# A change to a kernel

A Trainium2 kernel in Tile for eight cores. Each change is traced through the code before it is run; then its result is given, and at the end why.

## The inputs

From the reference program:

~~~python
kernel_name = 'mk_seq_preln_d1_jaxref_r8_99ad74'
_drawn_inputs = setup_float32
def setup_float32(seed: int=0):
    np.random.seed(seed)
    _w = jnp.asarray
    def _L0_attn_setup():
        import jax, jax.numpy as jnp
        import numpy as np
        import math
        HIDDEN = 512
        NUM_HEADS = 32
        HEAD_DIM = HIDDEN // NUM_HEADS
        SCALE = 1.0 / HEAD_DIM
        def _alibi_slopes(n_heads: int) -> np.ndarray:
            cp2 = 2 ** math.floor(math.log2(n_heads))
            base = 2 ** (-2 ** (-(math.log2(cp2) - 3)))
            slopes = base ** np.arange(1, cp2 + 1, dtype=np.float32)
            if cp2 != n_heads:
                extra_base = 2 ** (-2 ** (-(math.log2(2 * cp2) - 3)))
                n_rem = min(cp2, n_heads - cp2)
                extra = extra_base ** np.arange(1, 1 + 2 * n_rem, 2, dtype=np.float32)
                slopes = np.concatenate([slopes, extra])
            return slopes.astype(np.float32)
        key = jax.random.key(0)
        k1, k2, k3, k4, k5 = jax.random.split(key, 5)
        B, S = (2, 256)
        return {'hidden_states': jax.random.normal(k1, (B, S, HIDDEN), dtype=jnp.float32), 'w_attn': jax.random.normal(k2, (HIDDEN, 3 * HIDDEN), dtype=jnp.float32) * 0.02, 'b_attn': jnp.zeros((3 * HIDDEN,), dtype=jnp.float32), 'w_proj': jax.random.normal(k3, (HIDDEN, HIDDEN), dtype=jnp.float32) * 0.02, 'b_proj': jnp.zeros((HIDDEN,), dtype=jnp.float32)}
    _L0_attn_in = _L0_attn_setup()
    def _L0_ffn_setup():
        import jax, jax.numpy as jnp
        import numpy as np
        HIDDEN = 512
        INTER = 1376
        key = jax.random.key(0)
        k0, k1, k2, k3 = jax.random.split(key, 4)
        scale_h = 1.0 / np.sqrt(HIDDEN)
        scale_i = 1.0 / np.sqrt(INTER)
        return {'x': jax.random.normal(k0, (4, 32, HIDDEN), dtype=jnp.float32), 'w_gate': jax.random.normal(k1, (INTER, HIDDEN), dtype=jnp.float32) * scale_h, 'w_up': jax.random.normal(k2, (INTER, HIDDEN), dtype=jnp.float32) * scale_h, 'w_down': jax.random.normal(k3, (HIDDEN, INTER), dtype=jnp.float32) * scale_i}
    _L0_ffn_in = _L0_ffn_setup()
    _d = {'L0_attn_hidden_states': _L0_attn_in['hidden_states'], 'L0_attn_w_attn': _L0_attn_in['w_attn'], 'L0_attn_b_attn': _L0_attn_in['b_attn'], 'L0_attn_w_proj': _L0_attn_in['w_proj'], 'L0_attn_b_proj': _L0_attn_in['b_proj'], 'L0_ffn_w_gate': _L0_ffn_in['w_gate'], 'L0_ffn_w_up': _L0_ffn_in['w_up'], 'L0_ffn_w_down': _L0_ffn_in['w_down']}
    _x0 = _d['L0_attn_hidden_states']
    _d['L0_attn_hidden_states'] = jax.random.normal(jax.random.fold_in(jax.random.key(0), 1), (4, 512, 512), dtype=_x0.dtype)
    del _x0
    return _d
def setup_float32(seed=0):
    import zlib
    import numpy as np
    out = dict(_drawn_inputs(seed))
    spreads = {'L0_attn_b_attn': (0.0, 0.1), 'L0_attn_b_proj': (0.0, 0.1)}
    factors = {}
    for name, (base, spread) in spreads.items():
        noise = np.random.default_rng([zlib.crc32(name.encode()), seed]).standard_normal(out[name].shape)
        drawn = base * np.exp(spread * noise) if base else spread * noise
        out[name] = jnp.asarray(drawn.astype(out[name].dtype))
    for name, factor in factors.items():
        out[name] = (out[name] * factor).astype(out[name].dtype)
    return out
def setup_inputs():
    return {k: jnp.asarray(v).astype(jnp.bfloat16) for k, v in setup_float32(0).items()}
~~~

## The kernel

This version passes the check below.

~~~python
import numpy as np
import ml_dtypes
import concourse.bass as bass
import concourse.tile as tile
from concourse import mybir
from concourse.kernels.custom_comms.operand import get_peer_info
from concourse.libnrt import PhysicalAddress, logical_to_physical_core_id
F32 = mybir.dt.float32
BF16 = mybir.dt.bfloat16
ACT = mybir.ActivationFunctionType
ALU = mybir.AluOpType
PSUM = bass.MemoryType.PSUM
ENG = mybir.EngineType
S, H, NH, HD, P = 512, 512, 32, 16, 128
NL = 16
NIT = 11
VC = 17
LIMIT = 15.0
WIDE = range(6, 20)
EPS = 1e-5
GROUP = [list(range(8))]
UNITS = (
    (("full", 0, 0), ("last", 0, 1), ("full", 1, 0)),
    (("full", 0, 0), ("full", 0, 1), ("full", 0, 2), ("last", 0, 3), ("full", 1, 2), ("full", 1, 0), ("full", 1, 1)),
)
def input_shard_spec():
    batch = ("core_a", "core_b")
    return {
        "L0_attn_hidden_states": (batch, None, None),
        "L0_ffn_w_gate": (None, batch),
        "L0_ffn_w_up": (None, batch),
        "L0_ffn_w_down": (batch, None),
    }
def _slopes():
    return ((2.0 ** (-0.25)) ** np.arange(1, NH + 1, dtype=np.float64)).reshape(2, 1, NL)
def _decay_table():
    sl = _slopes()
    p = np.arange(P).reshape(1, P, 1)
    lift = np.maximum(0.0, 127.0 * sl - 43.0)
    tab = np.ones((2, P, 6, NL))
    tab[1, :32, 5, :] = 0.0
    tab[:, :, 0, :] = np.exp(sl * (p - 127) + lift)
    for d in range(1, 4):
        tab[:, :, d, :] = np.exp(-128.0 * d * sl)
    tab[:, :, 4, :] = sl
    return tab.astype(np.float32)
def _rel_table():
    q = np.arange(S).reshape(S, 1)
    k = np.arange(S).reshape(1, S)
    rel = np.where(k <= q, (k - q).astype(np.float64), -1e30)
    return rel.reshape(4, P, S).astype(np.float32)
def _code_tables():
    lam = 64.0
    p = np.arange(P)
    bits = np.stack([(p >> b) & 1 for b in range(7)]).astype(np.float64)
    kc = np.zeros((16, P))
    kc[0:7], kc[7:14], kc[14] = bits, 1.0 - bits, 1.0
    qc = lam * kc
    qc[14] = -7.0 * lam
    rows = np.arange(P)
    k_out = np.zeros((P, 2, 4, P))
    q_out = np.zeros((P, 2, 2, 4, P))
    for r in rows:
        k_out[r] = kc[r % 16]
        q_out[r, :, (r // 16) % 2, :, :] = qc[r % 16]
    return k_out.astype(ml_dtypes.bfloat16), q_out.astype(ml_dtypes.bfloat16)
def _head_blocks():
    m = np.zeros((P, 8), dtype=np.float32)
    for p in range(P):
        m[p, p // 16] = 1.0 / 16.0
    return m.astype(ml_dtypes.bfloat16)
def _head_masks():
    m = np.zeros((P, 2), dtype=np.float32)
    for p in range(P):
        m[p, (p // 16) % 2] = 1.0 / 16.0
    return m
def vidx(d, kt):
    return (0, 4, 7, 9)[d] + kt
def peer(arm, rank):
    dst = PhysicalAddress.from_phys(
        logical_to_physical_core_id(arm.logical - arm.logical % 8 + rank, 0), node_id=arm.pa.node_id
    )
    info = get_peer_info(arm.pa, dst)
    return {"pid": info.peer_pid, "routing_id": info.peer_routing_id, "dma_engine_mask": info.peer_dma_mask}
def lanes(arm, rank):
    return bin(peer(arm, rank)["dma_engine_mask"]).count("1")
def kernel(tc, ins, outs):
    nc = tc.nc
    out = outs[0]
    x = ins["L0_attn_hidden_states"]
    w_attn, b_attn = ins["L0_attn_w_attn"], ins["L0_attn_b_attn"]
    w_proj, b_proj = ins["L0_attn_w_proj"], ins["L0_attn_b_proj"]
    w_gate, w_up, w_down = ins["L0_ffn_w_gate"], ins["L0_ffn_w_up"], ins["L0_ffn_w_down"]
    ident_d = nc.inline_tensor(np.eye(P, dtype=np.float32).astype(ml_dtypes.bfloat16), name="identc")
    hm_d = nc.inline_tensor(_head_masks(), name="hmc")
    decay_d = nc.inline_tensor(_decay_table(), name="decayc")
    blk_d = nc.inline_tensor(_head_blocks(), name="blkc")
    rel_d = nc.inline_tensor(_rel_table(), name="relc")
    kcode, qcode = _code_tables()
    kcode_d = nc.inline_tensor(kcode, name="kcodec")
    qcode_d = nc.inline_tensor(qcode, name="qcodec")
    with (
        tc.tile_pool(name="const", bufs=1) as cp,
        tc.tile_pool(name="work", bufs=2) as wp,
        tc.tile_pool(name="prob", bufs=20) as pp,
        tc.tile_pool(name="psc", bufs=2, space=PSUM) as psc,
        tc.tile_pool(name="psa", bufs=2, space=PSUM) as psa,
        tc.tile_pool(name="psv", bufs=2, space=PSUM) as psv,
    ):
        xt = cp.tile([P, 4, H], BF16, name="xt")
        xv = x[0].rearrange("(t p) h -> t p h", p=P)
        for t in range(4):
            (nc.sync if t % 2 == 0 else nc.scalar).dma_start(out=xt[:, t, :], in_=xv[t])
        ident = cp.tile([P, P], BF16, name="ident")
        nc.scalar.dma_start(out=ident[:], in_=ident_d[:])
        mhalf = cp.tile([P, 2], F32, name="mhalf")
        nc.vector.memset(mhalf[:], -0.5)
        scr = cp.tile([P, 2], F32, name="scr")
        nc.scalar.activation(out=scr[:], in_=mhalf[:], func=ACT.Exp)
        par = nc.sync.snap(nc.sync.partition_id() % 2)
        wq = cp.tile([P, 4, 3, 2 * P], BF16, name="wq")
        wq_v = w_attn.rearrange("(k p) (j two c) -> two p k j c", p=P, j=3, two=2)
        wg_n = cp.tile([P, 6, P], BF16, name="wg_n")
        wu_n = cp.tile([P, 6, P], BF16, name="wu_n")
        wd_n = cp.tile([P, 768], BF16, name="wd_n")
        brow = cp.tile([1, 6, P], BF16, name="brow")
        wtab = cp.tile([P, 6, NL], F32, name="wtab")
        nc.sync.dma_start(
            out=brow[0:1, 0:2, :],
            in_=b_attn[0:H].rearrange("(two i c) -> two i c", two=2, i=2)[bass.ds(par, 1)],
        )
        for j in (0, 1):
            nc.sync.dma_start(out=wq[:, :, j, :], in_=wq_v[bass.ds(par, 1), :, :, j, :].squeeze(0))
        nc.scalar.dma_start(
            out=brow[0:1, 2:6, :].rearrange("p (i h) c -> p i h c", i=2),
            in_=b_attn[2 * H : 3 * H].rearrange("(h i c) -> i h c", h=2, i=2).unsqueeze(0),
        )
        hm = cp.tile([P, 2], F32, name="hm")
        nc.scalar.dma_start(out=hm[:], in_=hm_d[:])
        nc.sync.dma_start(out=wtab[:], in_=decay_d[bass.ds(par, 1)].squeeze(0))
        nc.sync.dma_start(out=wg_n[:], in_=w_gate[bass.ds(par * 608, 768), :].rearrange("(m p) h -> p m h", p=P))
        nc.sync.dma_start(out=wu_n[:], in_=w_up[bass.ds(par * 608, 768), :].rearrange("(m p) h -> p m h", p=P))
        nc.sync.dma_start(out=wq[:, :, 2, :], in_=wq_v[bass.ds(par, 1), :, :, 2, :].squeeze(0))
        nc.sync.dma_start(out=wd_n[:], in_=w_down[:, bass.ds(par * 608, 768)])
        xres = cp.tile([P, 2, H], BF16, name="xres")
        nc.sync.dma_start(
            out=xres[:], in_=x[0].rearrange("(c two p) h -> two p c h", two=2, p=P)[bass.ds(par, 1)].squeeze(0)
        )
        wpj = cp.tile([P, 4, H], BF16, name="wpj")
        nc.sync.dma_start(out=wpj[:], in_=w_proj.rearrange("(k p) h -> p k h", p=P))
        bpb = cp.tile([P, H], BF16, name="bpb")
        nc.sync.dma_start(out=bpb[:], in_=b_proj[:].unsqueeze(0).to_broadcast([P, H]))
        xb = cp.tile([P, 2, H], F32, name="xb")
        km = cp.tile([P, 2, 4, S], BF16, name="km")
        warm = cp.tile([P, 512], BF16, name="warm")
        nc.vector.memset(warm[:], 0.0)
        nc.gpsimd.memset(km[:, 1].bitcast(F32), 0.0)
        one = cp.tile([1, P], BF16, name="one")
        nc.vector.memset(one[:], 1.0)
        nc.vector.memset(km[:, 0].bitcast(F32), 0.0)
        vp = cp.tile([P, 10, NL, VC], BF16, name="vp")
        blk = cp.tile([P, 8], BF16, name="blk")
        nc.sync.dma_start(out=blk[:], in_=blk_d[:])
        wall = [cp.tile([P, 8, 768], BF16, name=f"wall{j}") for j in range(3)]
        xatt = [cp.tile([P, 2, 2, P], BF16, name=f"xatt{c}") for c in range(2)]
        yall = [cp.tile([P, 8, H], BF16, name="yall0")] + [cp.tile([P, 8, H // 2], BF16, name=f"yall1{h}") for h in range(2)]
        att = [cp.tile([P, 2, 2, P], BF16, name=f"att{c}") for c in range(2)]
        for t in yall[1:]:
            nc.gpsimd.memset(t[:].bitcast(F32), 0.0)
        def stoke(n):
            wu = psa.tile([P, 512], F32, name="wu", tag="acc")
            for _ in range(n):
                nc.tensor.matmul(wu[:], lhsT=warm[:, 0:P], rhs=warm[:], start=True, stop=True)
        xnT = cp.tile([P, 4, S], BF16, name="xnT")
        xst = cp.tile([P, 4, 2, 6], F32, name="xst")
        xmv = cp.tile([P, 4, 2], F32, name="xmv")
        xrs = cp.tile([P, 4], F32, name="xrs")
        def stats_x(tt, hf):
            cols = slice(256 * hf, 256 * hf + 256)
            nc.vector.bn_stats(out=xst[:, tt, hf, :], in_=xt[:, tt, cols])
        def aggr_x(tt):
            nc.vector.bn_aggr(out=xmv[:, tt, :], in_=xst[:, tt])
        def eps_x(t0, t1):
            nc.vector.tensor_scalar_add(out=xrs[:, t0:t1], in0=xmv[:, t0:t1, 1], scalar1=EPS)
        def rstd_x(t0, t1):
            nc.gpsimd.tensor_tensor(out=xrs[:, t0:t1], in0=xrs[:, t0:t1], in1=mhalf[:, 0 : t1 - t0], op=ALU.pow)
        xn_of = {}
        def norm_x(tt):
            xn = wp.tile([P, H], BF16, name="xn", tag="xn", bufs=4)
            nc.vector.tensor_scalar(
                out=xn[:], in0=xt[:, tt, :], scalar1=xmv[:, tt, 0:1], scalar2=xrs[:, tt : tt + 1], op0=ALU.subtract,
                op1=ALU.mult,
            )
            xn_of[tt] = xn
        def transpose_x(tts, pool, tag):
            pt = pool.tile([P, len(tts), 4, P], BF16, name="pt", tag=tag)
            for n, tt in enumerate(tts):
                for k in range(4):
                    nc.tensor.transpose(pt[:, n, k, :], xn_of[tt][:, k * P : (k + 1) * P], ident[:])
            return pt
        def transpose_copy(tts, pt, put):
            put(
                out=xnT[:, :, tts[0] * P : (tts[-1] + 1) * P].rearrange("p k (t q) -> p t k q", q=P),
                in_=pt[:],
            )
        qm = cp.tile([P, 2, 2, S], BF16, name="qm")
        kT = cp.tile([P, 2, S], BF16, name="kT")
        peak = cp.tile([P, 2, 2, 2], F32, name="peak")
        def spread(i, u, eng):
            toks = slice(256 * u, 256 * u + 256)
            for g in range(4):
                rows = slice(32 * g, 32 * g + 32)
                eng.tensor_copy(out=km[rows, i, g, toks], in_=kT[rows, i, toks])
        bcol = cp.tile([P, 8], F32, name="bcol")
        def bias_columns():
            pb = psa.tile([P, 6], F32, name="pbc", tag="acc")
            for n in range(6):
                nc.tensor.matmul(pb[:, n : n + 1], lhsT=brow[0:1, n, :], rhs=one[:, 0:1], start=True, stop=True)
            nc.scalar.copy(out=bcol[:, 0:6], in_=pb[:])
            nc.scalar.activation(out=bcol[:, 6:8], in_=pb[:, 0:2], func=ACT.Abs)
        acc = {}
        def proj(j, u, i):
            dst = acc[j, u, i] = (psv, psa)[j].tile([P, 256], F32, name="pqk", tag=("pv", "acc")[j])
            toks = slice(256 * u, 256 * u + 256)
            for k in range(4):
                nc.tensor.matmul(
                    dst[:], lhsT=wq[:, k, j, i * P : (i + 1) * P], rhs=xnT[:, k, toks], start=k == 0, stop=k == 3
                )
        def k_store(u, i):
            nc.scalar.copy(out=kT[:, i, 256 * u : 256 * u + 256], in_=acc[1, u, i][:])
        def q_store(u, i):
            pq = acc[0, u, i]
            nc.vector.scalar_tensor_tensor(
                out=qm[:, i, :, 256 * u : 256 * u + 256],
                in0=pq[:].unsqueeze(1).to_broadcast([P, 2, 256]),
                scalar=bcol[:, i : i + 1],
                in1=hm[:].unsqueeze(2).to_broadcast([P, 2, 256]),
                op0=ALU.add,
                op1=ALU.mult,
            )
        qb = cp.tile([P, 2, 2], F32, name="qb")
        def q_store_scalar(u, i):
            for h in range(2):
                nc.scalar.activation(
                    out=qm[:, i, h, 256 * u : 256 * u + 256], in_=acc[0, u, i][:], func=ACT.Identity,
                    bias=qb[:, i, h : h + 1], scale=hm[:, h : h + 1],
                )
        def q_peak(u, i):
            nc.vector.tensor_reduce(
                out=peak[:, u, 0, i : i + 1], in_=acc[0, u, i][:], axis=mybir.AxisListType.X, op=ALU.max,
                apply_absolute_value=True,
            )
        def k_peak(u, i):
            nc.vector.tensor_reduce(
                out=peak[:, u, 1, i : i + 1], in_=acc[1, u, i][:], axis=mybir.AxisListType.X, op=ALU.max,
                apply_absolute_value=True,
            )
        def k_peak_stored(u):
            nc.vector.tensor_reduce(
                out=peak[:, u, 1, :], in_=kT[:, :, 256 * u : 256 * u + 256], axis=mybir.AxisListType.X, op=ALU.max,
                apply_absolute_value=True,
            )
        prod = cp.tile([P, 2, 2], BF16, name="prod")
        def bound_products():
            top = cp.tile([P, 2], F32, name="top")
            nc.vector.tensor_tensor(
                out=peak[:, :, 0, :], in0=peak[:, :, 0, :], in1=bcol[:, 6:8].unsqueeze(1).to_broadcast([P, 2, 2]),
                op=ALU.add,
            )
            nc.vector.tensor_tensor(out=top[:], in0=peak[:, 0, 1, :], in1=peak[:, 1, 1, :], op=ALU.max)
            nc.vector.tensor_tensor(
                out=prod[:], in0=peak[:, :, 0, :], in1=top[:].unsqueeze(1).to_broadcast([P, 2, 2]), op=ALU.mult
            )
        def bound_flag():
            okf = cp.tile([1, 33], F32, name="okf")
            oki = cp.tile([1, 1], mybir.dt.int32, name="oki")
            pb = psv.tile([1, 32], F32, name="pb", tag="pv")
            for n in range(4):
                nc.tensor.matmul(
                    pb[:, 8 * n : 8 * n + 8], lhsT=prod[:, n // 2, n % 2 : n % 2 + 1], rhs=blk[:], start=True, stop=True
                )
            nc.vector.tensor_scalar(
                out=okf[:, 0:32], in0=pb[:], scalar1=LIMIT, scalar2=1.0, op0=ALU.is_le, op1=ALU.min, accum_out=okf[:, 32:33]
            )
            nc.vector.tensor_copy(out=oki[:], in_=okf[:, 32:33])
            return oki
        def v_proj(kt, pool, tag):
            pv = pool.tile([P, 2 * P], F32, name="pvp", tag=tag)
            for k in range(4):
                nc.tensor.matmul(
                    pv[:], lhsT=xnT[:, k, kt * P : (kt + 1) * P], rhs=wq[:, k, 2, :], start=k == 0, stop=k == 3
                )
            return pv
        def v_store(kt, pv):
            nc.vector.tensor_tensor(
                out=vp[:, vidx(0, kt), :, 0:16],
                in0=pv[:].rearrange("p (h d) -> p h d", h=NL),
                in1=wtab[:, 0, :].unsqueeze(2).to_broadcast([P, NL, 16]),
                op=ALU.mult,
            )
        def v_scale(d, kt):
            nc.gpsimd.tensor_tensor(
                out=vp[:, vidx(d, kt), :, :],
                in0=vp[:, vidx(0, kt), :, :],
                in1=wtab[:, d, :].unsqueeze(2).to_broadcast([P, NL, VC]),
                op=ALU.mult,
            )
        mine = [cp.tile([P, 768], BF16, name=f"mine{j}") for j in range(3)]
        def weight_prep(j, pool, tag):
            src = (wg_n, wu_n, wd_n)[j]
            pt = pool.tile([P, 6, P], BF16, name="wt", tag=tag)
            for m in range(6):
                blk = src[:, m, :] if j < 2 else src[:, m * P : (m + 1) * P]
                nc.tensor.transpose(pt[:, m, :], blk, ident[:])
            return pt
        def weight_copy(j, pt):
            lo = 0
            if j == 2:
                lo = 1
                nc.vector.tensor_scalar(
                    out=mine[2][:, 0:P], in0=pt[:, 0, :], scalar1=wtab[:, 5, 0:1], scalar2=None, op0=ALU.mult
                )
            nc.vector.tensor_copy(out=mine[j][:, lo * P :], in_=pt[:, lo:, :].rearrange("p m q -> p (m q)"))
        def weight_send(cc, j):
            dst, sem = wall[j], cc.sems[(0, 1, 15)[j]]
            inc = cc.remote_dma_broadcast_einops(
                dst[:], mine[j][:], remote_sem=sem, repeat="R p f -> S p R f", local_sem=cc.sems[(8, 9, 16)[j]]
            )
            cc.wait_inc(sem, inc, acquire=[dst[:]])
        def scores(c, kind, i, kt, gp, wide):
            sc = psc.tile([P, 2, 512], F32, name="sc", tag="sc")
            parts = [(i, 2 * c, 2, 0)] if kind == "full" else [(0, kt, 1, 0), (1, kt, 1, 256)]
            for ii, t, n, o in parts:
                for g in range(2):
                    rg = 2 * gp + g
                    cols = slice(kt * P, (kt + 1) * P)
                    rows = slice(0, P) if wide else slice(32 * rg, 32 * rg + 32)
                    nc.tensor.matmul(
                        sc[:, g, o : o + 256 * n],
                        lhsT=km[:, ii, rg, cols] if wide else kT[rows, ii, cols],
                        rhs=qm[rows, ii, :, t * P : (t + n) * P],
                        start=True,
                        stop=True,
                    )
            return sc
        def prob(c, kind, i, kt, gp, sc):
            pt = pp.tile([P, 2, 2, 2, P], BF16, name="pt", tag="pt")
            nc.scalar.activation(out=pt[:].rearrange("p g t h q -> p (g t h q)"), in_=sc[:].rearrange("p g f -> p (g f)"), func=ACT.Exp)
            if kt >= 2 * c:
                dg = pt[:].rearrange("p g h t q -> p (g h) t q")[:, :, 0, :] if kind == "full" else pt[:].rearrange("p g i h q -> p (g i h) q")
                nc.gpsimd.affine_select(
                    out=dg, in_=dg, pattern=[[0, dg.shape[1]], [1, P]], compare_op=ALU.is_ge, fill=0.0, base=0,
                    channel_multiplier=-1,
                )
            return pt
        pvt = {}
        seen = {}
        def attend(c, kind, i, kt, gp, pt):
            total = (2 * c + 1) * 16 + 8
            parts = [(i, 2 * c, 0), (i, 2 * c + 1, 1)] if kind == "full" else [(0, kt, 0), (1, kt, 1)]
            for ii, t, s in parts:
                if (c, ii) not in pvt:
                    pvt[c, ii] = psv.tile([P, 2, 8, VC], F32, name="pv", tag="pv")
                    seen[c, ii] = 0
                for g in range(2):
                    for hh in range(2):
                        h = 2 * (2 * gp + g) + hh
                        n = seen[c, ii] = seen[c, ii] + 1
                        nc.tensor.matmul(
                            pvt[c, ii][:, t - 2 * c, h, :],
                            lhsT=pt[:, g, hh, s, :] if kind == "full" else pt[:, g, s, hh, :],
                            rhs=vp[:, vidx(t - kt, kt), 8 * ii + h, :],
                            start=n == 1,
                            stop=n == total,
                        )
                if seen[c, ii] == total and c == 1:
                    normalize(c, ii, pvt[c, ii])
        def normalize(c, i, pv):
            rd = wp.tile([P, 2, 8], F32, name="rd", tag="rd")
            nc.vector.reciprocal(out=rd[:], in_=pv[:, :, :, 16])
            nc.vector.tensor_tensor(
                out=att[c][:, :, i, :].rearrange("p t (h d) -> p t h d", d=HD),
                in0=pv[:, :, :, 0:HD],
                in1=rd[:].unsqueeze(3).to_broadcast([P, 2, 8, HD]),
                op=ALU.mult,
            )
        def exchange(cc, c, parts, sem, local):
            n = 0
            for arm in tc.SwitchCoreId([ENG.Pool], n=128):
                r = arm.logical % 8
                pr = r % 2
                to = peer(arm, r ^ 1)
                n = 0
                for i in parts:
                    cc.remote_dma(xatt[c][:, pr, i, :], att[c][:, 1 - pr, i, :], remote_sem=sem, local_sem=local, **to)
                    n += lanes(arm, r ^ 1)
                for i in parts:
                    nc.gpsimd.tensor_copy(out=xatt[c][:, pr, i, :], in_=att[c][:, pr, i, :])
                cc.wait_inc(
                    local, n, acquire_for_writing=[att[c][:, 1 - pr, i, :] for i in parts], block_collective=True
                )
            cc.wait_inc(sem, n, acquire=[xatt[c][:, h, i, :] for h in range(2) for i in parts])
        sent = {}
        def send_out(cc, piece, y, sem, rows, cols, queues):
            sent[piece] = y
            dst = yall[piece]
            src_v = dst[:].rearrange("p (b two) h -> two p b h", two=2)
            dst_v = out[:, rows, cols].rearrange("b (two p) h -> two p b h", two=2)
            def store():
                for two in range(2):
                    queues[two].dma_start(out=dst_v[two], in_=src_v[two])
            for arm in tc.SwitchCoreId([ENG.Pool] + ([ENG.SP] if piece == 0 else []), n=128):
                r = arm.logical % 8
                if piece == 0:
                    cc.remote_dma(dst[:, r, :], y[:], remote_sem=sem, **peer(arm, 0))
                else:
                    cc.remote_dma(dst[:, r, :], y[:], remote_sem=sem, local_sem=cc.sems[12 + piece], **peer(arm, 0))
                if r == 0:
                    tot = 0
                    for s in range(8):
                        pa = PhysicalAddress.from_phys(
                            logical_to_physical_core_id(arm.logical + s, 0), node_id=arm.pa.node_id
                        )
                        tot += bin(get_peer_info(pa, arm.pa).peer_dma_mask).count("1")
                    cc.wait_inc(sem, tot, acquire=[dst[:]])
                    if piece == 0:
                        store()
                if piece == 2:
                    for p in (1, 2):
                        cc.wait_inc(
                            cc.sems[12 + p], lanes(arm, 0), acquire_for_writing=[sent[p][:]], block_collective=True
                        )
            if piece > 0:
                store()
        late, hold = [], []
        def flush(n=100):
            while late and n:
                late.pop(0)()
                n -= 1
        vcopy, scopy = nc.vector.tensor_copy, nc.scalar.copy
        def layer_norm(po_parts):
            n = len(po_parts)
            st = wp.tile([P, n, 6], F32, name="st", tag=f"stb{n}")
            mv = wp.tile([P, 2], F32, name="mv", tag="mvb")
            rs = wp.tile([P, 1], F32, name="rs", tag="rsb")
            for hf, po in enumerate(po_parts):
                nc.vector.bn_stats(out=st[:, hf, :], in_=po)
            nc.vector.bn_aggr(out=mv[:], in_=st[:])
            nc.vector.tensor_scalar_add(out=rs[:], in0=mv[:, 1:2], scalar1=EPS)
            return mv, rs
        def rsqrt(rs):
            nc.gpsimd.tensor_tensor(out=rs[:], in0=rs[:], in1=mhalf[:, 0:1], op=ALU.pow)
        def xn_part(xn, x1, mv, rs, cols):
            nc.vector.tensor_scalar(
                out=xn[:, cols], in0=x1[:, cols], scalar1=mv[:, 0:1], scalar2=rs[:, 0:1], op0=ALU.subtract, op1=ALU.mult
            )
        def post_first(cc):
            c = 0
            po = psa.tile([P, 512], F32, name="po", tag="acc")
            attnT = wp.tile([P, 4, P], BF16, name="attnT", tag="attnT")
            pt = psa.tile([P, 4, P], BF16, name="ptp", tag="acc")
            for i in range(2):
                for h in range(2):
                    nc.tensor.transpose(pt[:, 2 * i + h, :], xatt[c][:, h, i, :], ident[:])
            nc.vector.tensor_tensor(
                out=attnT[:], in0=pt[:], in1=bcol[:, 2:6].unsqueeze(2).to_broadcast([P, 4, P]), op=ALU.add
            )
            yield
            for n in range(4):
                i, h = divmod(n, 2)
                nc.tensor.matmul(po[:], lhsT=attnT[:, n, :], rhs=wpj[:, 2 * h + i, :], start=n == 0, stop=n == 3)
                if n == 1:
                    yield
            xn = wp.tile([P, H], BF16, name="xn2", tag="xn2")
            x1 = wp.tile([P, H], F32, name="x1", tag="x1")
            nc.vector.tensor_tensor(out=x1[:], in0=po[:], in1=xb[:, 0, :], op=ALU.add)
            mv, rs = layer_norm([x1[:]])
            yield
            rsqrt(rs)
            yield
            xn_part(xn, x1, mv, rs, slice(0, H))
            yield
            pt = psa.tile([P, 4, P], BF16, name="pt2", tag="acc")
            x2T = wp.tile([P, 4, P], BF16, name="x2T", tag="x2T")
            for k in range(4):
                nc.tensor.transpose(pt[:, k, :], xn[:, k * P : (k + 1) * P], ident[:])
            nc.vector.tensor_copy(out=x2T[:], in_=pt[:])
            yield
            yield from ffn(cc, 0, x1, x2T)
        def post_last(cc):
            c = 1
            half = [slice(0, 256), slice(256, 512)]
            attnT = wp.tile([P, 4, P], BF16, name="attnT", tag="attnT")
            for i in range(2):
                pt = psc.tile([P, 2, P], BF16, name="ptp", tag="sc")
                for h in range(2):
                    nc.tensor.transpose(pt[:, h, :], xatt[c][:, h, i, :], ident[:])
                nc.vector.tensor_tensor(
                    out=attnT[:, 2 * i : 2 * i + 2, :], in0=pt[:],
                    in1=bcol[:, 2 + 2 * i : 4 + 2 * i].unsqueeze(2).to_broadcast([P, 2, P]), op=ALU.add,
                )
                yield
                if i == 0:
                    po = [psv.tile([P, 256], F32, name="po", tag="pv") for _ in half]
                for p, cols in zip(po, half):
                    for h in range(2):
                        nc.tensor.matmul(
                            p[:], lhsT=attnT[:, 2 * i + h, :], rhs=wpj[:, 2 * h + i, cols],
                            start=i == 0 and h == 0, stop=i == 1 and h == 1,
                        )
                if i == 0:
                    yield
            xh = wp.tile([P, H], BF16, name="xh", tag="xh")
            xn = wp.tile([P, H], BF16, name="xn2", tag="xn2")
            x1 = wp.tile([P, H], F32, name="x1", tag="x1")
            for p, cols in zip(po, half):
                nc.vector.tensor_tensor(out=x1[:, cols], in0=p[:], in1=xb[:, 1, cols], op=ALU.add)
            for cols in half:
                nc.scalar.copy(out=xh[:, cols], in_=x1[:, cols])
            mv, rs = layer_norm([x1[:, cols] for cols in half])
            rsqrt(rs)
            yield
            x2T = wp.tile([P, 4, P], BF16, name="x2T", tag="x2T")
            for hf, cols in enumerate(half):
                xn_part(xn, xh, mv, rs, cols)
            yield
            for hf, cols in enumerate(half):
                pt = psv.tile([P, 2, P], BF16, name="pt2", tag="pv")
                for k in range(2):
                    nc.tensor.transpose(pt[:, k, :], xn[:, (2 * hf + k) * P : (2 * hf + k + 1) * P], ident[:])
                (vcopy, scopy)[1 - hf](out=x2T[:, 2 * hf : 2 * hf + 2, :], in_=pt[:])
            yield
            yield from ffn(cc, 1, x1, x2T)
        def ffn(cc, c, x1, x2T):
            hT = wp.tile([P, NIT, P], BF16, name="hT", tag="hT")
            ncol = 1 if c == 0 else 2
            w, js = H // ncol, 4 // ncol
            pds = {}
            def down(hcol, it):
                if it == 0:
                    pds[hcol] = psc.tile([P, js, P], F32, name="pd", tag="sc")
                pd = pds[hcol]
                half, m = (0, it) if it < 5 else (1, it - 5)
                nc.tensor.matmul(
                    pd[:],
                    lhsT=hT[:, it, :],
                    rhs=wall[2][:].rearrange("p (j two) f -> p j two f", two=2)[
                        :, js * hcol : js * hcol + js, half, m * P : m * P + P
                    ],
                    start=it == 0,
                    stop=it == NIT - 1,
                )
                if it == NIT - 1:
                    y = wp.tile([P, w], BF16, name="y", tag=f"y{c}")
                    nc.vector.scalar_tensor_tensor(
                        out=y[:], in0=pd[:].rearrange("p j q -> p (j q)"), scalar=0.5, in1=x1[:, hcol * w : hcol * w + w],
                        op0=ALU.mult, op1=ALU.add,
                    )
                    piece = c + hcol
                    send_out(
                        cc, piece, y, cc.sems[5 + piece], slice(2 * c * P, (2 * c + 2) * P),
                        slice(hcol * w, hcol * w + w), [nc.sync, nc.scalar if piece == 2 else nc.sync],
                    )
            b0 = 0
            for nb in (2, 2, 2, 2, 2, 1) if c == 0 else (2, 2, 2, 2, 1, 1, 1):
                if c == 1 and b0 in (4, 6, 10):
                    pg = psv.tile([P, 2, 2, P], F32, name="pgs", tag="pv")
                else:
                    pg = psa.tile([P, 2, 2, P], F32, name="pg", tag="acc")
                th = wp.tile([P, 4, P], F32, name="th", tag="th", bufs=4)
                def gate_part(pg=pg, th=th, b0=b0, nb=nb):
                    nc.vector.scalar_tensor_tensor(
                        out=th[:, 0:nb, :], in0=th[:, 0:nb, :], scalar=1.0, in1=pg[:, 0, 0:nb, :], op0=ALU.add, op1=ALU.mult
                    )
                def up_part(pg=pg, th=th, b0=b0, nb=nb):
                    nc.vector.tensor_tensor(
                        out=hT[:, b0 : b0 + nb, :], in0=th[:, 0:nb, :], in1=pg[:, 1, 0:nb, :], op=ALU.mult
                    )
                for j in range(2):
                    for b in range(nb):
                        it = b0 + b
                        half, m = (0, it) if it < 5 else (1, it - 5)
                        for k in range(4):
                            o = m * P
                            nc.tensor.matmul(
                                pg[:, j, b, :],
                                lhsT=wall[j][:, 2 * k + half, o : o + P],
                                rhs=x2T[:, k, :],
                                start=k == 0,
                                stop=k == 3,
                            )
                        if b == nb - 1 and j == 1:
                            nc.scalar.activation(out=th[:, 0:nb, :], in_=pg[:, 0, 0:nb, :], func=ACT.Tanh, scale=0.5)
                            late.extend([gate_part, up_part])
                            if c == 1 or not hold:
                                flush()
                        yield
                b0 += nb
                if c == 0 and b0 == 10:
                    for it in range(6):
                        down(0, it)
                        yield
            if c == 0:
                for it in range(6, NIT):
                    down(0, it)
                    yield
            else:
                for hcol, it in (
                    [(0, it) for it in range(8)]
                    + [(1, it) for it in range(3)]
                    + [(0, it) for it in range(8, NIT)]
                    + [(1, it) for it in range(3, NIT)]
                ):
                    down(hcol, it)
        def pump(gen, n):
            for _ in range(n):
                if next(gen, "end") == "end":
                    return
        todo = [(c, *un, gp) for c in range(2) for un in UNITS[c] for gp in range(2)]
        made, raw = [], []
        done = [0]
        def sc(n=1):
            for _ in range(n):
                raw.append(scores(*todo[len(raw)], len(raw) in WIDE))
        def ex(n=1):
            for _ in range(n):
                made.append(prob(*todo[len(made)], raw[len(made)]))
        def at(n=1):
            for _ in range(n):
                attend(*todo[done[0]], made[done[0]])
                done[0] += 1
        def exact():
            vraw = cp.tile([P, 4, NL, HD], BF16, name="vraw")
            slow = cp.tile([P, 4, NL, VC], BF16, name="slow")
            rw = cp.tile([P, NL], F32, name="rw")
            rel = cp.tile([P, S], F32, name="rel")
            sb = cp.tile([P, S], F32, name="sb")
            pr = cp.tile([P, S], BF16, name="pr")
            prT = cp.tile([P, 4, P], BF16, name="prT")
            qs = cp.tile([P, P], BF16, name="qs")
            ks = cp.tile([P, S], BF16, name="ks")
            vs = cp.tile([P, 4, HD], BF16, name="vs")
            tiny = cp.tile([P, 4], F32, name="tiny")
            nc.vector.memset(slow[:], 1.0)
            for kt in (2, 3):
                pv = psc.tile([P, 2 * P], F32, name="xv", tag="sc")
                for k in range(4):
                    nc.tensor.matmul(
                        pv[:], lhsT=xnT[:, k, kt * P : (kt + 1) * P], rhs=wq[:, k, 2, :], start=k == 0, stop=k == 3
                    )
                nc.vector.tensor_copy(out=vraw[:, kt], in_=pv[:].rearrange("p (h d) -> p h d", d=HD))
            for kt in range(2):
                nc.vector.reciprocal(out=rw[:], in_=vp[:, vidx(0, kt), :, 16])
                nc.vector.tensor_tensor(
                    out=vraw[:, kt], in0=vp[:, vidx(0, kt), :, 0:HD], in1=rw[:].unsqueeze(2).to_broadcast([P, NL, HD]),
                    op=ALU.mult,
                )
            for i in range(2):
                for u in range(2):
                    spread(i, u, nc.vector)
            with tc.For_i(0, 4) as t:
                nc.sync.dma_start(out=rel[:], in_=rel_d[bass.ds(t, 1)].squeeze(0))
                with tc.For_i(0, 2) as i, tc.For_i(0, 4) as g, tc.For_i(0, 2) as hh:
                    one = [bass.ds(i, 1), bass.ds(g, 1), bass.ds(hh, 1)]
                    nc.vector.tensor_copy(
                        out=qs[:],
                        in_=qm[:].rearrange("p i h (t q) -> p i h t q", q=P)[:, one[0], one[2], bass.ds(t, 1), :]
                        .squeeze(3).squeeze(2).squeeze(1),
                    )
                    nc.vector.tensor_copy(out=ks[:], in_=km[:, one[0], one[1], :].squeeze(2).squeeze(1))
                    nc.vector.tensor_copy(
                        out=vs[:],
                        in_=vraw[:].rearrange("p k (i g h) d -> p i g h k d", i=2, h=2)[:, one[0], one[1], one[2]]
                        .squeeze(3).squeeze(2).squeeze(1),
                    )
                    nc.vector.tensor_copy(
                        out=tiny[:, 3:4],
                        in_=wtab[:, 4, :].rearrange("p (i g h) -> p i g h", i=2, h=2)[:, one[0], one[1], one[2]]
                        .squeeze(3).squeeze(2),
                    )
                    ps = psc.tile([P, S], F32, name="xs", tag="sc")
                    nc.tensor.matmul(ps[:], lhsT=qs[:], rhs=ks[:], start=True, stop=True)
                    nc.vector.scalar_tensor_tensor(
                        out=sb[:], in0=rel[:], scalar=tiny[:, 3:4], in1=ps[:], op0=ALU.mult, op1=ALU.add
                    )
                    nc.vector.tensor_reduce(
                        out=tiny[:, 0:1], in_=sb[:], axis=mybir.AxisListType.X, op=ALU.max, negate=True
                    )
                    nc.scalar.activation(
                        out=pr[:], in_=sb[:], func=ACT.Exp, bias=tiny[:, 0:1], accum_out=tiny[:, 1:2]
                    )
                    px = psc.tile([P, 4, P], BF16, name="px", tag="sc")
                    for kt in range(4):
                        nc.tensor.transpose(px[:, kt, :], pr[:, kt * P : (kt + 1) * P], ident[:])
                    nc.vector.tensor_copy(out=prT[:], in_=px[:])
                    po = psc.tile([P, HD], F32, name="xo", tag="sc")
                    for kt in range(4):
                        nc.tensor.matmul(
                            po[:], lhsT=prT[:, kt, :], rhs=vs[:, kt, :], start=kt == 0, stop=kt == 3
                        )
                    nc.vector.reciprocal(out=tiny[:, 2:3], in_=tiny[:, 1:2])
                    nc.vector.tensor_scalar(
                        out=slow[:].rearrange("p t (i g h) d -> p t i g h d", i=2, h=2)[
                            :, bass.ds(t, 1), one[0], one[1], one[2], 0:HD
                        ].squeeze(4).squeeze(3).squeeze(2).squeeze(1),
                        in0=po[:], scalar1=tiny[:, 2:3], scalar2=None, op0=ALU.mult,
                    )
            nc.sync.dma_start(out=kT[:].rearrange("p i (t k) -> p i t k", t=4), in_=kcode_d[:])
            nc.sync.dma_start(out=qm[:].rearrange("p i h (t q) -> p i h t q", q=P), in_=qcode_d[:])
            for u in range(2):
                spread(0, u, nc.vector)
            nc.vector.memset(vp[:, 4:10], 0.0)
            nc.vector.memset(wtab[:, 1:4, :], 0.0)
            nc.vector.memset(wtab[:, 0, :], 1.0)
            nc.vector.memset(xnT[:, :, 256:512], 0.0)
            for kt in (2, 3):
                nc.vector.tensor_copy(out=xnT[:, kt - 2, kt * P : (kt + 1) * P], in_=ident[:])
                nc.vector.tensor_copy(
                    out=wq[:, kt - 2, 2, :].rearrange("p (h d) -> p h d", d=HD), in_=slow[:, kt, :, 0:HD]
                )
            nc.vector.tensor_copy(out=vp[:, 0:4], in_=slow[:])
            for i in range(2):
                nc.vector.tensor_copy(out=pvt[0, i][:], in_=slow[:, 0:2, 8 * i : 8 * i + 8, :])
            for (c, kind, i, kt, gp), pt in list(zip(todo, made))[done[0] :]:
                nc.vector.memset(pt[:], 0.0)
                if kt >= 2 * c:
                    for s in range(1 if kind == "full" else 2):
                        for g in range(2):
                            nc.vector.tensor_copy(
                                out=pt[:, g, :, s, :] if kind == "full" else pt[:, g, s], in_=ident[:].unsqueeze(1).to_broadcast([P, 2, P])
                            )
        with tc.collective(
            replica_groups=GROUP,
            shared_outs=[t[:] for t in wall] + [xatt[0][:], xatt[1][:]] + [t[:] for t in yall],
            sems=17,
        ) as cc:
            with tc.manual_schedule(engines={ENG.PE, ENG.Activation, ENG.DVE, ENG.Pool}):
                stats_x(0, 0)
                stats_x(0, 1)
                stats_x(1, 0)
                aggr_x(0)
                stats_x(1, 1)
                eps_x(0, 1)
                rstd_x(0, 1)
                aggr_x(1)
                eps_x(1, 2)
                rstd_x(1, 2)
                norm_x(0)
                norm_x(1)
                stats_x(2, 0)
                stoke(10)
                p0 = transpose_x([0], psc, "sc")
                p1 = transpose_x([1], psc, "sc")
                transpose_copy([0], p0, scopy)
                transpose_copy([1], p1, vcopy)
                stats_x(2, 1)
                stats_x(3, 0)
                stats_x(3, 1)
                aggr_x(2)
                aggr_x(3)
                eps_x(2, 4)
                rstd_x(2, 4)
                nc.gpsimd.tensor_copy(
                    out=vp[:, 0:4, :, 16], in_=wtab[:, 0, :].unsqueeze(1).to_broadcast([P, 4, NL])
                )
                bias_columns()
                for h in range(2):
                    nc.gpsimd.tensor_tensor(
                        out=qb[:, :, h], in0=bcol[:, 0:2], in1=hm[:, h : h + 1].to_broadcast([P, 2]), op=ALU.mult
                    )
                proj(0, 0, 0)
                proj(1, 0, 0)
                k_store(0, 0)
                spread(0, 0, nc.gpsimd)
                q_store(0, 0)
                proj(1, 0, 1)
                proj(0, 0, 1)
                k_store(0, 1)
                norm_x(2)
                norm_x(3)
                sc(2)
                ex(2)
                q_peak(0, 0)
                p2 = transpose_x([2, 3], psa, "acc")
                transpose_copy([2, 3], p2, vcopy)
                q_store(0, 1)
                wt = weight_prep(0, psa, "acc")
                pv0 = v_proj(0, psv, "pv")
                v_store(0, pv0)
                weight_copy(0, wt)
                weight_send(cc, 0)
                v_scale(1, 0)
                proj(1, 1, 0)
                k_store(1, 0)
                sc(2)
                ex(2)
                q_peak(0, 1)
                proj(0, 1, 0)
                proj(1, 1, 1)
                q_store(1, 0)
                k_store(1, 1)
                q_peak(1, 0)
                proj(0, 1, 1)
                q_store_scalar(1, 1)
                k_peak_stored(0)
                k_peak(1, 1)
                v_scale(2, 0)
                pv1 = v_proj(1, psa, "acc")
                sc(2)
                ex(2)
                at(2)
                q_peak(1, 1)
                nc.vector.tensor_reduce(
                    out=peak[:, 1, 1, 0:1], in_=kT[:, 0, 256:512], axis=mybir.AxisListType.X, op=ALU.max,
                    apply_absolute_value=True,
                )
                bound_products()
                v_store(1, pv1)
                wts = [weight_prep(1, psa, "acc")]
                oki = bound_flag()
                v_scale(3, 0)
                sc()
                ex()
                at(2)
                wts.append(weight_prep(2, psa, "acc"))
                at(2)
                sc()
                ex()
                sc()
                ex()
                safe = nc.values_load(oki[0:1, 0:1], min_val=0, max_val=1)
                with tc.If(safe == 0):
                    exact()
                for i in range(2):
                    normalize(0, i, pvt[0, i])
                exchange(cc, 0, [0, 1], cc.sems[2], cc.sems[10])
                weight_copy(1, wts[0])
                weight_send(cc, 1)
                first, last = post_first(cc), post_last(cc)
                weight_copy(2, wts[1])
                spread(0, 1, nc.vector)
                weight_send(cc, 2)
                for d, kt in ((1, 1), (2, 1)):
                    v_scale(d, kt)
                nc.gpsimd.tensor_tensor(out=xb[:, 0, :], in0=xres[:, 0, :], in1=bpb[:], op=ALU.add)
                pv2 = v_proj(2, psv, "pv")
                v_store(2, pv2)
                at()
                sc()
                ex()
                pv3 = v_proj(3, psa, "acc")
                v_store(3, pv3)
                pump(first, 1)
                spread(1, 1, nc.vector)
                at()
                sc()
                ex()
                pump(first, 1)
                v_scale(1, 2)
                at()
                sc()
                ex()
                pump(first, 1)
                at()
                sc()
                pump(first, 1)
                ex()
                at()
                sc()
                ex()
                spread(1, 0, nc.vector)
                pump(first, 1)
                at()
                sc()
                ex()
                sc()
                ex()
                pump(first, 1)
                at()
                sc()
                ex()
                pump(first, 1)
                at()
                assert done[0] == 14
                exchange(cc, 1, [0], cc.sems[3], cc.sems[11])
                nc.gpsimd.tensor_tensor(out=xb[:, 1, :], in0=xres[:, 1, :], in1=bpb[:], op=ALU.add)
                for n in (2, 1, 1):
                    sc()
                    ex()
                    pump(first, n)
                    at()
                hold.append(1)
                pump(first, 1)
                at()
                pump(first, 1)
                at()
                at()
                exchange(cc, 1, [1], cc.sems[4], cc.sems[12])
                for j in range(3):
                    cc.wait_inc(
                        cc.sems[(8, 9, 16)[j]], nc.gpsimd.remote_dma_broadcast_local_sem_inc,
                        acquire_for_writing=[mine[j][:]], block_collective=True,
                    )
                pump(last, 1)
                flush()
                pump(first, 5)
                pump(last, 1)
                flush()
                pump(first, 2)
                pump(last, 1)
                flush()
                pump(first, 2)
                pump(last, 1)
                flush(2)
                pump(first, 10)
                pump(last, 1)
                flush(2)
                pump(last, 1)
                pump(first, 2)
                flush()
                hold.clear()
                pump(first, 4)
                pump(last, 1)
                pump(first, 1000)
                pump(last, 1000)
~~~

## The check

Each version is built for the chip and then run in the instruction-level simulator with its race detector on. The run must end, and the outputs must be finite and agree with the reference within bounds. A version can fail by a data race, a semaphore race, a deadlock, NaN or inf, wrong values, a read of memory that it has not written, or a refusal by the build. The simulator fills memory that was never written with NaN and refuses most reads of bytes that still belong to an earlier tile. Tile gives a tile its slot at its first write; tiles of one tag take their slots in the order in which the code first writes them, while other ready work may be reordered; a deadlock over slots is found when the kernel is built.

## Change 1, to the kernel above

~~~diff
--- before.py
+++ after.py
@@ -180,6 +180,21 @@
             nc.vector.bn_stats(out=xst[:, tt, hf, :], in_=xt[:, tt, cols])
         def aggr_x(tt):
             nc.vector.bn_aggr(out=xmv[:, tt, :], in_=xst[:, tt])
+        sums = cp.tile([P, 2, 2], F32, name="sums")
+        msq = cp.tile([P, 2], F32, name="msq")
+        junk = cp.tile([P, H], BF16, name="junk")
+        def sums_x(tt):
+            for n, func in enumerate((ACT.Identity, ACT.Square)):
+                nc.scalar.activation(out=junk[:], in_=xt[:, tt, :], func=func, accum_out=sums[:, n, tt - 2 : tt - 1])
+        def var_x():
+            mean = xmv[:, 2:4, 0]
+            nc.gpsimd.tensor_scalar(out=mean, in0=sums[:, 0, :], scalar1=1.0 / H, scalar2=None, op0=ALU.mult)
+            nc.gpsimd.tensor_scalar(
+                out=xrs[:, 2:4], in0=sums[:, 1, :], scalar1=1.0 / H, scalar2=EPS, op0=ALU.mult, op1=ALU.add
+            )
+            nc.gpsimd.tensor_tensor(out=msq[:], in0=mean, in1=mean, op=ALU.mult)
+            nc.gpsimd.tensor_tensor(out=xrs[:, 2:4], in0=xrs[:, 2:4], in1=msq[:], op=ALU.subtract)
+            nc.gpsimd.tensor_scalar(out=xrs[:, 2:4], in0=xrs[:, 2:4], scalar1=EPS, scalar2=None, op0=ALU.max)
         def eps_x(t0, t1):
             nc.vector.tensor_scalar_add(out=xrs[:, t0:t1], in0=xmv[:, t0:t1, 1], scalar1=EPS)
         def rstd_x(t0, t1):
@@ -238,13 +253,6 @@
                 op0=ALU.add,
                 op1=ALU.mult,
             )
-        qb = cp.tile([P, 2, 2], F32, name="qb")
-        def q_store_scalar(u, i):
-            for h in range(2):
-                nc.scalar.activation(
-                    out=qm[:, i, h, 256 * u : 256 * u + 256], in_=acc[0, u, i][:], func=ACT.Identity,
-                    bias=qb[:, i, h : h + 1], scale=hm[:, h : h + 1],
-                )
         def q_peak(u, i):
             nc.vector.tensor_reduce(
                 out=peak[:, u, 0, i : i + 1], in_=acc[0, u, i][:], axis=mybir.AxisListType.X, op=ALU.max,
@@ -735,6 +743,8 @@
             sems=17,
         ) as cc:
             with tc.manual_schedule(engines={ENG.PE, ENG.Activation, ENG.DVE, ENG.Pool}):
+                sums_x(2)
+                sums_x(3)
                 stats_x(0, 0)
                 stats_x(0, 1)
                 stats_x(1, 0)
@@ -747,36 +757,26 @@
                 rstd_x(1, 2)
                 norm_x(0)
                 norm_x(1)
-                stats_x(2, 0)
                 stoke(10)
                 p0 = transpose_x([0], psc, "sc")
                 p1 = transpose_x([1], psc, "sc")
                 transpose_copy([0], p0, scopy)
                 transpose_copy([1], p1, vcopy)
-                stats_x(2, 1)
-                stats_x(3, 0)
-                stats_x(3, 1)
-                aggr_x(2)
-                aggr_x(3)
-                eps_x(2, 4)
+                var_x()
                 rstd_x(2, 4)
                 nc.gpsimd.tensor_copy(
                     out=vp[:, 0:4, :, 16], in_=wtab[:, 0, :].unsqueeze(1).to_broadcast([P, 4, NL])
                 )
                 bias_columns()
-                for h in range(2):
-                    nc.gpsimd.tensor_tensor(
-                        out=qb[:, :, h], in0=bcol[:, 0:2], in1=hm[:, h : h + 1].to_broadcast([P, 2]), op=ALU.mult
-                    )
                 proj(0, 0, 0)
                 proj(1, 0, 0)
                 k_store(0, 0)
                 spread(0, 0, nc.gpsimd)
+                norm_x(2)
                 q_store(0, 0)
                 proj(1, 0, 1)
                 proj(0, 0, 1)
                 k_store(0, 1)
-                norm_x(2)
                 norm_x(3)
                 sc(2)
                 ex(2)
@@ -801,7 +801,6 @@
                 k_store(1, 1)
                 q_peak(1, 0)
                 proj(0, 1, 1)
-                q_store_scalar(1, 1)
                 k_peak_stored(0)
                 k_peak(1, 1)
                 v_scale(2, 0)
@@ -818,6 +817,7 @@
                 v_store(1, pv1)
                 wts = [weight_prep(1, psa, "acc")]
                 oki = bound_flag()
+                q_store(1, 1)
                 v_scale(3, 0)
                 sc()
                 ex()
~~~

### Trace

1. The diff, in order.
 - New const tiles `sums` [P,2,2] F32, `msq` [P,2] F32, `junk` [P,512] BF16. New `sums_x` (Activation, reads `xt`) and `var_x` (Pool, writes `xmv[:, 2:4, 0]` and `xrs[:, 2:4]`).
 - `qb` and `q_store_scalar` go.
 - `sums_x(2)` and `sums_x(3)` open the schedule.
 - The DVE statistics for tiles 2 and 3 go, and `var_x()` replaces them.
 - The two Pool writes of `qb` go. `norm_x(2)` moves ahead of `q_store(0, 0)`.
 - `q_store_scalar(1, 1)` goes from after `proj(0, 1, 1)`.
 - `q_store(1, 1)` on DVE appears after `oki = bound_flag()`. It reads `acc[0,1,1]` (pool `psv`, tag "pv", 2 slots) and writes `qm[:, 1, :, 256:512]`.

2. New statistics: are the indices right? For tt=2 the accumulators are `sums[:, 0, 0:1]` (Identity) and `sums[:, 1, 0:1]` (Square); for tt=3 they are column 1. All four columns are written before `var_x` reads `sums[:, 0, :]` and `sums[:, 1, :]`. `junk` is written four times by one engine and never read. The Trainium skill's ScalarE table page says that the accumulator output adds the fp32 results along the free dim, so these are the sum and the sum of squares over 512 columns.

3. Does `var_x` compute variance plus EPS? mean = sum/512; `xrs` = sq/512 + EPS; `msq` = mean²; `xrs` minus `msq`; then max with EPS. Inputs are unit normal in bfloat16, so mean² is small and fp32 cancellation is harmless. The max keeps the pow base positive. `rstd_x(2, 4)` raises to -0.5 as before. All operands are SBUF, so Pool may touch them. The variance column `xmv[:, 2:4, 1]` is no longer written; its reader `eps_x(2, 4)` went with it, and `norm_x` reads only `xmv[:, tt, 0:1]` and `xrs`. No unwritten read here.

4. Does moving `norm_x(2)` earlier create a cycle? On DVE it waits for Pool's `rstd_x(2, 4)`. That needs `var_x`, which needs the two `sums_x` calls at the head of Activation, and those need only the load DMAs of `xt`. Pool's earlier work, `rstd_x(0, 1)` and `rstd_x(1, 2)`, needs DVE's `eps_x`, all before `norm_x(2)`. Tag "xn" has 4 buffers for 4 tiles. No cycle.

5. Space: growth is 16 + 8 + 1024 bytes before padding, less `qb`; a rough sum of the SBUF tiles stays near 200,000 bytes against about 208 KiB usable. That is more than 5 KiB clear.

6. `qb` removal: its only reader was `q_store_scalar`, also removed. `bcol[:, 0:2]` is still read by `q_store`. Closed.

7. Is `qm[:, 1, :, 256:512]` written before use? `todo` holds 6 chunk-0 entries (3 units × 2 gp), and `sc(2)` three times consumes indices 0 to 5, whose token columns are below 256. Index 6 is the first chunk-1 score, issued by `sc()` after `q_store(1, 1)`, and it reads i=0. `exact()` also reads `qm` later. Value order is sound.

8. Slots of tag "pv" in `psv` (2 slots), in first-write order:
 - `acc[0,0,0]` → slot 0
 - `acc[0,0,1]` → slot 1
 - `pv0` → slot 0, after `q_store(0, 0)` and `q_peak(0, 0)`
 - `acc[0,1,0]` → slot 1, after `q_store(0, 1)` and `q_peak(0, 1)`
 - `acc[0,1,1]` → slot 0, after `v_store(0, pv0)`
 - `pvt[0,0]` → slot 1, after `q_store(1, 0)` and `q_peak(1, 0)`
 - `pb` of `bound_flag` → next
 - `pvt[0,1]` → after that

 The early rows all have their readers on DVE before the later claim is needed, so they proceed.

9. Can `pb` obtain a slot? `pvt[0,0]` is first written by `at(2)`, which stands before `bound_products()`. Its last reader is `normalize(0, i, pvt[0, i])` after the `If`, and `attend` normalizes itself only when `c == 1`. Slot 1 is therefore held far past `bound_flag`. Only slot 0 remains, held by `acc[0,1,1]`.

10. When is `acc[0,1,1]` finished? Its readers are now `q_peak(1, 1)` on DVE, before `bound_products()`, and `q_store(1, 1)` on DVE, after `bound_flag()` returns. A tile is released only after all its accessors. Before the change the second reader was `q_store_scalar(1, 1)` on Activation, well ahead of `pb`; that early release went with the removed line.

11. DVE order around the spot: `q_peak(1, 1)`, the `tensor_reduce` into `peak[:, 1, 1, 0:1]`, `bound_products`, `v_store(1, pv1)`, then from `bound_flag` the line `nc.vector.tensor_scalar(out=okf[:, 0:32], in0=pb[:], ...)` and `nc.vector.tensor_copy(out=oki[:], ...)`, then `q_store(1, 1)`. The block is `tc.manual_schedule(engines={ENG.PE, ENG.Activation, ENG.DVE, ENG.Pool})`, which names DVE, so its written order is taken as its queue order. The PSUM page of the Trainium skill states that the VectorE queue is strict FIFO.

12. Following the waits: the first `pb` matmul on PE waits for slot 0; slot 0 waits for `q_store(1, 1)`; `q_store(1, 1)` sits behind the `tensor_scalar` that reads `pb`; that read waits for the `pb` matmuls. The circle has no exit. Could `q_store(1, 1)` run early because its inputs (`acc[0,1,1]`, `bcol`, `hm`) are ready? Only if DVE were reordered, and the manual schedule lists DVE. Could `pb` use another bank? Its tag is "pv" with `bufs=2`, so no.

13. Remaining slot use: tag "acc" in `psa` keeps its order, since `acc[0,*]` lives in `psv`; tag "sc" is unchanged. No semaphore of the collective is touched.

14. Weighing: the statistics rewrite and the `norm_x(2)` move close cleanly. The moved `q_store(1, 1)` makes the third "pv" tile wait on a reader queued behind its own consumer, on every core and independent of timing. The forecast is a slot deadlock, expected at the build; the residual doubt is whether the schedule could lift the store ahead of the flag.

Verdict before the run: it deadlocks (chance of passing: 4 in 100).

### Result

The version deadlocked.

~~~text
concourse.bass_interp.DeadlockException: Deadlock detected!
Tile pb_414 (needed by I-415, InstMatmult from kernel.py::287) is waiting for a slot of tag 'pv' of pool 'psv' (bufs=2); all of that tag's slots are held by pqk_356, pv_381.
If the tiles on a line above must be live at the same time, raise bufs= for their tag or give some of them another tag.
Core 0, ins I-416, InstMatmult from kernel.py::287 deadlocked waiting for instruction I-415, InstMatmult from kernel.py::287 to start in instruction I-416
Core 0, ins I-417, InstMatmult from kernel.py::287 deadlocked waiting for instruction I-415, InstMatmult from kernel.py::287 to start in instruction I-417
Core 0, ins I-419, InstTensorScalarPtr from kernel.py::290 deadlocked waiting for instruction I-416, InstMatmult from kernel.py::287 to complete in instruction I-419
Core 0, ins I-419, InstTensorScalarPtr from kernel.py::290 deadlocked waiting for instruction I-418, InstMatmult from kernel.py::287 to complete in instruction I-419
Core 0, ins I-419, InstTensorScalarPtr from kernel.py::290 deadlocked waiting for instruction I-417, InstMatmult from /opt
~~~

## Trying a fix

Steps 9 to 12 found it: `pb_414` (I-415) waits while `pqk_356`, likely `acc[0,1,1]`, and `pv_381`, likely `pvt[0,0]`, hold 'pv'; I-419 is the flag's `tensor_scalar`. The message is cut. The moved `q_store(1, 1)` is to be put ahead of `bound_flag()`.

~~~diff
--- before.py
+++ after.py
@@ -817,6 +817,6 @@
                 v_store(1, pv1)
                 wts = [weight_prep(1, psa, "acc")]
+                q_store(1, 1)
                 oki = bound_flag()
-                q_store(1, 1)
                 v_scale(3, 0)
                 sc()
~~~

The store needs only `acc[0,1,1]`, `bcol` and `hm`, all produced earlier, so DVE reaches it and frees the slot for `pb`. The flag's `tensor_scalar` then frees a slot for `pvt[0,1]`, first written by the next `at(2)`. No tile is added by the patch. The remaining risk is a fault in the new statistics that the deadlock hid, such as accuracy or the accumulator outputs; steps 2 to 5 find none. Chance of passing: 90 in 100.

The patched version passed the check.

The passing run confirms that the build finds slots for the "pv" tiles and that the outputs with the new statistics stay within bounds; the patched version was not run on a chip. The patch cures the fault. It gives up one part of the change: the flag's `tensor_scalar` on DVE now stands behind `q_store(1, 1)` instead of ahead of it.

## Why change 1 failed

A slot is released only after every accessor of its tile, as step 10 says; the message's line on held slots agrees. Before the change `q_store_scalar(1, 1)` read `acc[0,1,1]` on Activation and `q_peak(1, 1)` read it on DVE ahead of the flag. Neither read stood behind a consumer of `pb`, so the slot came free in time.

On a chip. The build stops while the instructions are being ordered, so no program exists and nothing reaches a chip.

The trace in hindsight. The forecast was right for the right cause: steps 9 to 12 decided it, and the tile named `pqk` and the tile named `pv` in the message match steps 9 and 10, apart from the slot numbers.

Step 5 holds: the printed SBUF tiles, with the 20 slots of tag "pt" and the tiles of `exact()`, sum to about 203,000 bytes before padding.

Step 8 is false in "`acc[0,1,0]` → slot 1, after `q_store(0, 1)` and `q_peak(0, 1)`": on DVE `v_store(0, pv0)` precedes `q_peak(0, 1)`, so the slot of `pv0` is released first and `acc[0,1,0]` need not wait for that peak. The rows for `acc[0,1,1]` and `pvt[0,0]` are false with it: `acc[0,1,1]` takes the other slot, which is free only after `q_peak(0, 1)`, and `pvt[0,0]` takes the slot that `acc[0,1,0]` leaves. The slot numbers of steps 9 and 12 carry the same swap; which two tiles hold the slots at `pb` is unaffected.

The failing run settles step 14's doubt: the store was not lifted ahead of the flag. The run of the patched version agrees with steps 2 to 4 on the new statistics and the moved `norm_x(2)`.

To carry over. When a tile's last read moves to a later place on a manually ordered engine, list the tiles of its tag first written in between, and check that none needs its slot for work which that engine must wait for, directly or through another engine, before the moved read.
